# A change to a kernel

A Trainium2 kernel in raw Bass. Each change is traced through the code before it is run; then its result is given, and at the end why.

## The inputs

From the reference program:

~~~python
kernel_name = 'mk_adaln_ffn_d2_seqx_r4_35e4f6'
~~~

The reference program's inputs, by name, type and shape:

~~~text
x: float32 [8, 256, 1024]
itok_B_1_14: int32 [8]
itok_B_1_7: int32 [8]
L0_cond_weight: float32 [16, 1024, 1024]
L0_ffn_gamma: float32 [1024]
L0_ffn_beta: float32 [1024]
L0_ffn_w1: float32 [1024, 1024]
L0_ffn_b1: float32 [1024]
L0_ffn_w3: float32 [1024, 1024]
L0_ffn_b3: float32 [1024]
L1_cond_weight: float32 [1024, 1024]
L1_cond_bias: float32 [1024]
L1_cond_lora_a_weights: float32 [8, 16, 1024]
L1_cond_lora_b_weights: float32 [8, 1024, 16]
L1_cond_scaling_factors: float32 [8]
L1_ffn_W_res: float32 [16, 1024]
L1_ffn_W_pre: float32 [4, 1024]
L1_ffn_W_post: float32 [4, 1024]
L1_ffn_H_res_base: float32 [4, 4]
L1_ffn_H_pre_base: float32 [4]
L1_ffn_H_post_base: float32 [4]
L1_ffn_gate: float32 [1]
L1_ffn_W_branch: float32 [256, 256]
~~~

## The kernel

This version passes the check below. Parts that the changes do not touch are left out, as marked.

~~~python
from contextlib import ExitStack
import concourse.bass as bass
from concourse import mybir
F32 = mybir.dt.float32
F32R = mybir.dt.float32r
BF16 = mybir.dt.bfloat16
F16 = mybir.dt.float16
I32 = mybir.dt.int32
ALU = mybir.AluOpType
ACT = mybir.ActivationFunctionType
AX = mybir.AxisListType
P = 128
# ... lines 13 to 20 left out
def adaln_ffn(nc, x_tok, x_tr, cond_w, ids_cond, ids_lora, gamma, beta, w1, b1, w3, b3, base_w, base_w_nat,
              lora_a, lora_bt, lora_b_nat, bias_row, bias_col, scaling, head_w, head_base, gate, branch_w, out):
    NB, _, NTOK, D = x_tok.shape
# ... lines 24 to 26 left out
    NT = NB * NTOK
    H2 = D // 2
    NA, RANK = lora_bt.shape[0], lora_bt.shape[1]
    NS = 4
    C = D // NS
# ... lines 32 to 55 left out
    def wait(eng, sem, n):
        if isinstance(n, int) and n <= 0:
            return
        eng.wait_ge(sem, n)
    with ExitStack() as ctx:
# ... lines 61 to 89 left out
        def sem(name):
            return ctx.enter_context(nc.semaphore(name))
        PS = ctx.enter_context(nc.psum_tensor("PS", [P, 8, H2], F32))
# ... lines 93 to 161 left out
        wbst = sb("wbst", [P, 2, C], F32)
        wb_hi = sb("wb_hi", [P, 2, C], F32R)
        wb_lo = sb("wb_lo", [P, 2, C], F32R)
        fbuf = sb("fbuf", [P, S], F32)
        a_st = sb("a_st", [P, KC, RANK], F32)
        xp = [sb(f"xp{t}", [P, C], F32) for t in range(NTOK)]
# ... lines 168 to 170 left out
        sq = sb("sq", [P, D], F32)
# ... lines 172 to 174 left out
        hp = sb("hp", [P, NT, 2, NS], F32)
# ... lines 176 to 185 left out
        my = [sb(f"my{i}", [P, NS, C], F32) for i in range(MIX)]
        mr = [sb(f"mr{i}", [P, NS, C], F32) for i in range(MIX)]
# ... lines 188 to 191 left out
        br = sb("br", [P, NB, NTOK * C], F32)
# ... lines 193 to 196 left out
        hs = [sb(f"hs{g}", [P, NS, GROUP, NS], F32) for g in range(2)]
        rest.close()
        part_w.close()
        ny = [sb_in(ctx, f"ny{i}", [P, NS, C], F32) for i in range(LAST)]
        nr = [sb_in(ctx, f"nr{i}", [P, NS, C], F32) for i in range(LAST)]
        vec_ld, bias_ld, ids_ld, ones_set = sem("vec_ld"), sem("bias_ld"), sem("ids_ld"), sem("ones_set")
        high = [sem(f"high{i}") for i in range(PAIRS - 1)]
        low = [sem(f"low{i}") for i in range(PAIRS - 1)]
        id_zero, id_set, id16_set = sem("id_zero"), sem("id_set"), sem("id16_set")
        misc_ld, wb_split, b_set, b_ld = sem("misc_ld"), sem("wb_split"), sem("b_set"), sem("b_ld")
        st_ld = [sem(f"st_ld{i}") for i in range(ST)]
        st_max, st_inv, st_q, st_T, st_ev = sem("st_max"), sem("st_inv"), sem("st_q"), sem("st_T"), sem("st_ev")
        diag_set, sc_mm, sc_ev = sem("diag_set"), sem("sc_mm"), sem("sc_ev")
        v_mm, v_sb, v_T, v_hi, v_lo = sem("v_mm"), sem("v_sb"), sem("v_T"), sem("v_hi"), sem("v_lo")
        c_mm, c_sb, c_st = sem("c_mm"), sem("c_sb"), sem("c_st")
        wld = [sem(f"wld{i}") for i in range(PAIRS)]
        first_ld = sem("first_ld")
        whi_done, wlo_done, l0_pair, l0_evac = sem("whi_done"), sem("wlo_done"), sem("l0_pair"), sem("l0_evac")
        ln_stat = sem("ln_stat")
        ln_step, ln_sqrt, q1_done, q2_done = sem("ln_step"), sem("ln_sqrt"), sem("q1_done"), sem("q2_done")
        t1_done, e1_done, m1_done, o1_done = sem("t1_done"), sem("e1_done"), sem("m1_done"), sem("o1_done")
        t3_done, e3_done, m3_done, o3_done = sem("t3_done"), sem("e3_done"), sem("m3_done"), sem("o3_done")
        g_pre, g_act, g_step = sem("g_pre"), sem("g_act"), sem("g_step")
        xr_ld, xb3_done, x1_done = sem("xr_ld"), sem("xb3_done"), sem("x1_done")
        x1_st = [sem(f"x1_st{t}") for t in range(NTOK)]
        x1n_ld = [sem(f"x1n_ld{t}") for t in range(NTOK)]
        xt_done, xh_done, xl_done = sem("xt_done"), sem("xh_done"), sem("xl_done")
        a_ld, a_hi, a_lo, e_ld, e_hi, all_ld = sem("a_ld"), sem("a_hi"), sem("a_lo"), sem("e_ld"), sem("e_hi"), sem("all_ld")
# ... lines 225 to 231 stand in the diff
        sk_step, sk_exp = [sem(f"sk_step{i}") for i in range(CHAINS)], sem("sk_exp")
        k_step = [sem(f"k_step{i}") for i in range(CHAINS)]
        my_ld = [sem(f"my_ld{i}") for i in range(MIX)]
        o_st = [sem(f"o_st{i}") for i in range(MIX)]
        sel_set, mask_set = sem("sel_set"), sem("mask_set")
        hs_mm, hs_step, post_done, blk_done = sem("hs_mm"), sem("hs_sb"), sem("post_done"), sem("blk_done")
        pm_done, pm_ev, nblk_done, fm_done = sem("pm_done"), sem("pm_ev"), sem("nblk_done"), sem("fm_done")
        nx_ld = [sem(f"nx_ld{i}") for i in range(LAST)]
        ny_ld = [sem(f"ny_ld{i}") for i in range(LAST)]
        f_add, ablk_done = sem("f_add"), sem("ablk_done")
        n_st = sem("n_st")
        b_zero, pblk_done = sem("b_zero"), sem("pblk_done")
        gate_step, gate_exp = sem("gate_step"), sem("gate_exp")
        block = ctx.enter_context(nc.Block())
        B_LOADS = 6
        NW = 2 * KC
        NST = 3 * KC
        LN_OPS = 10
        def ln_sq(s, t):
            return (gbuf if s == 0 else x1buf)[t]
        G_OPS = 3
        HD_OPS = 14
# ... lines 254 to 261 stand in the diff
        def xp_bank(b):
            return T_BANK + 1 if b == NB - 2 else LG_BANK
        def chain_res(c):
            return hres[c // 2][:, c % 2 * HG:(c % 2 + 1) * HG]
        @block.sync
        def _(sp):
            sp.dma_start(ids[0:1, 0, :], ids_cond).then_inc(ids_ld, 16)
            sp.dma_start(ids[0:1, 1, :], ids_lora).then_inc(ids_ld, 16)
            def load_w(s, pr):
                load_w_only(s, pr)
                load_x(s, pr)
            def load_x(s, pr):
                xs = x_tr[s:s + 1, :, 2 * pr:2 * pr + 2, :].rearrange("a p c n -> (a p) c n")
                sp.dma_start(x_raw[pr][:, :, :], xs).then_inc(wld[pr], 16)
            def load_w_only(s, pr):
                a = sp.value_load(ids[0:1, 0, bass.ds(s, 1)], min_val=0, max_val=cond_w.shape[0] - 1)
                if s == GUEST:
                    sp.wait_ge(wlo_done, pr + 1)
                else:
                    wait(sp, l0_pair, (s - 1) * PAIRS + pr + 1)
                src = cond_w[bass.ds(a, 1), :, 2 * pr:2 * pr + 2, :].rearrange("a p c n -> (a p) c n")
                sp.dma_start(w_raw[pr][:, :, :], src).then_inc(wld[pr], 16)
            def load_base(pr):
                sp.wait_ge(l0_pair, (GUEST - 1) * PAIRS + pr + 1)
                sp.dma_start(w_raw[pr][:, :, :], base_w[:, 2 * pr:2 * pr + 2, :]).then_inc(wld[pr], 16)
            def load_stage(m):
                sp.dma_start(stage[m][:, :], (w1, w3)[m // KC][m % KC]).then_inc(st_ld[m], 16)
            def load_nat(c):
                sp.wait_ge(st_T, c + 1)
# ... lines 291 to 312 left out
            def load_xres(s):
                wait(sp, x1_done, NTOK * s)
# ... lines 315 to 374 left out
            def store_heads():
                sp.wait_ge(c_sb, 2)
                sp.dma_start(c_dram.rearrange("a r n -> (a r) n"), csb[:, 0, :]).then_inc(c_st, 16)
                sp.dma_start(cb_dram, csb[0:1, 1, :]).then_inc(c_st, 16)
            for s in range(2, NB - 1):
                if s == 2:
                    store_rows()
                if s == HEADS_3:
                    store_heads()
                    load_heads()
                if s + 1 == GUEST:
                    step_a_base(s)
                else:
                    step_a(s)
            def load_x1n(b, t):
                sp.wait_ge(x1_st[t], b * 16 + 16)
                wait(sp, xt_done, b * 4 + (2 * t - 2))
                sp.dma_start(x1n[t][:, :], x1_dram[bass.ds(NTOK * b + t, 1), :, :].rearrange("a p n -> (a p) n")
                             ).then_inc(x1n_ld[t], 16)
            def load_lora(b):
                a = sp.value_load(ids[0:1, 1, bass.ds(b, 1)], min_val=0, max_val=NA - 1)
                wait(sp, a_lo, b)
                sp.dma_start(a_st[:, :, :], lora_a[bass.ds(a, 1), :, :, :].rearrange("a p c r -> (a p) c r")).then_inc(a_ld, 16)
                wait(sp, e_hi, b)
                sp.dma_start(estage[32:32 + RANK, :], low_dram[RANK * b:RANK * (b + 1), :]).then_inc(e_ld, 16)
                for r in (0, 64):
                    sp.dma_start(estage[r:r + RANK, 0:D], lora_bt[bass.ds(a, 1), :, :].rearrange("a r n -> (a r) n")).then_inc(e_ld, 16)
                    sp.dma_start(estage[r:r + RANK, D:D + NH], c_dram[bass.ds(a, 1), :, :].rearrange("a r n -> (a r) n")).then_inc(e_ld, 16)
# ... lines 403 to 409 stand in the diff
                if not first:
                    store_y(b - 1)
                if not last:
                    for t in range(NTOK):
                        load_x1n(b + 1, t)
                    load_lora(b + 1)
            store_x1(NB - 3, 0)
            store_x1(NB - 3, 1)
            load_xres(NB - 2)
            sp.wait_ge(l0_pair, PAIRS * NB - 1)
            for t in range(NTOK):
                load_x1n(0, t)
            store_x1(NB - 2, 0)
            store_x1(NB - 2, 1)
            load_xres(NB - 1)
            for t in range(NTOK):
                load_x1n(1, t)
            sp.wait_ge(b_set, 1)
            sp.wait_ge(all_st, 64)
            sp.dma_start(estage[32 + RANK:33 + RANK, :], low_dram[NB * RANK:NB * RANK + 1, :]).then_inc(b_ld, 16)
            for r in (RANK, 64 + RANK):
                sp.dma_start(estage[r:r + 1, 0:D], bias_row).then_inc(b_ld, 16)
                sp.dma_start(estage[r:r + 1, D:D + NH], cb_dram).then_inc(b_ld, 16)
            sp.dma_start(wbst[:, :, :], branch_w).then_inc(b_ld, 16)
            load_lora(0)
            store_x1(NB - 1, 0)
            store_x1(NB - 1, 1)
            load_lora(1)
# ... lines 438 to 481 left out
        def _(pool):
# ... lines 483 to 487 left out
            for w in range(2):
                pool.wait_ge(st_inv, KC * (w + 1))
                for c in range(KC):
                    ins = nc.gpsimd.tensor_scalar(x1buf[w][:, c * P:(c + 1) * P], ident[:, :],
                                                  wsc[:, 1, KC * w + c:KC * w + c + 1], None, ALU.mult)
                ins.then_inc(diag_set, 1)
            def split_lo(pr):
                pool.wait_ge(whi_done, pr + 1)
                nc.gpsimd.tensor_tensor(w_lo[pr][:, :, :], w_raw[pr][:, :, :], w_hi[pr][:, :, :],
                                        ALU.subtract).then_inc(wlo_done, 1)
            def add_b3(s):
                pool.wait_ge(xr_ld, 16 * (s + 1))
                for t in range(NTOK):
                    nc.gpsimd.tensor_tensor(xres[:, t, :], xres[:, t, :], vecs[:, V_B3, :], ALU.add).then_inc(xb3_done, 1)
            pool.wait_ge(bias_ld, 16 * 2)
            for s in range(GUEST - 2):
                add_b3(s)
            split_lo(0)
            split_lo(1)
            split_lo(2)
            add_b3(GUEST - 2)
            split_lo(3)
            for s in range(GUEST - 1, NB):
                add_b3(s)
            def lora_lo(b):
                pool.wait_ge(a_hi, b + 1)
                nc.gpsimd.tensor_tensor(av_lo[:, :, 0:RANK], a_st[:, :, :], av_hi[:, :, 0:RANK],
                                        ALU.subtract).then_inc(a_lo, 1)
            pool.wait_ge(l0_pair, PAIRS * NB)
            pool.wait_ge(m1_done, 4 * NB)
            nc.gpsimd.memset(estage[:, :], 0.0)
            nc.gpsimd.memset(e_scale[:, :], 1.0)
            nc.gpsimd.memset(es[:, :].bitcast(F32), 0.0)
            nc.gpsimd.memset(ls[:, :].bitcast(F32), 0.0).then_inc(b_zero, 1)
# ... lines 522 to 540 stand in the diff
                if k >= BLK:
                    pool.wait_ge(pm_done, unit(k - BLK) + 1)
                nc.gpsimd.tensor_tensor(blk[k % BLK][:, :, :, :],
# ... lines 544 to 552 stand in the diff
        def _(act):
            def split_hi(pr):
                act.wait_ge(wld[pr], pair_loads(GUEST - 1, pr) + 16)
                if pr == PAIRS - 1:
                    act.wait_ge(all_st, 64)
                nc.scalar.activation(w_hi[pr][:, :, :], w_raw[pr][:, :, :], ACT.Copy).then_inc(whi_done, 1)
            def evac_stage(m):
                wq = (w1q, w3q)[m // KC]
                act.wait_ge(st_T, m + 1)
                nc.scalar.activation(wq[:, :, (m % KC) * P:(m % KC + 1) * P],
                                     PS[:, stage_bank(m), :].bitcast(F16).rearrange("p (c n) -> p c n", c=KC),
                                     ACT.Identity, bias=round_c[:, 1:2]).then_inc(st_ev, 1)
            def evac_scales(w, v):
                act.wait_ge(sc_mm, w + 1)
                nc.scalar.activation(vecs[:, v, :].rearrange("p (b n) -> p b n", b=2), PS[:, O_BANK:O_BANK + 2, :],
                                     ACT.Copy).then_inc(sc_ev, 1)
            def evac_l0(s, t):
                act.wait_ge(l0_pair, PAIRS * (s + 1))
                wait(act, t1_done, NTOK * (s - 1) + t + 1)
                nc.scalar.activation(hbuf[t][:, :].rearrange("p (b n) -> p b n", b=2), PS[:, 2 * t:2 * t + 2, :],
                                     ACT.Copy, accum_out=lnst[:, t, 1:2]).then_inc(l0_evac, 1)
            def statistics(s, t):
                j = NTOK * s + t
                act.wait_ge(l0_evac, j + 1)
                nc.scalar.activation(lnst[:, t, 0:1], lnst[:, t, 1:2], ACT.Copy, scale=-1.0 / D).then_inc(ln_stat, 1)
                act.wait_ge(ln_stat, 2 * j + 1)
                wait(act, x1_st[t], 16 * (s - 1))
                nc.scalar.activation(ln_sq(s, t)[:, :], hbuf[t][:, :], ACT.Square, bias=lnst[:, t, 0:1],
                                     accum_out=lnst[:, t, 10:11]).then_inc(ln_stat, 1)
# ... lines 582 to 596 left out
            def evac_T(s, t, which):
                done, ev = (t1_done, e1_done) if which == 1 else (t3_done, e3_done)
                if which == 1:
                    wait(act, m3_done, 4 * (s - 1) + 2 * t + 2)
# ... lines 601 to 675 left out
            def evac_xT(b, t):
                for h in range(2):
                    act.wait_ge(xt_done, 4 * b + 2 * t + h + 1)
                    wait(act, l1_done, 4 * (b - 1) + 2 * t + 2)
# ... lines 680 to 725 left out
                    return
                if s == GUEST - 1:
                    split_hi(2)
                gelu(s - 1, 1)
                ln_root(s, 0)
                quant2(s - 1, 1)
                statistics(s, 1)
            for s in range(2, NB):
                step_a(s)
            def lora_hi(b):
                act.wait_ge(a_ld, 16 * (b + 1))
                wait(act, ll_done, b)
                nc.scalar.activation(av_hi[:, :, 0:RANK], a_st[:, :, :], ACT.Copy).then_inc(a_hi, 1)
            def stack_hi(b):
                act.wait_ge(e_ld, 16 * 7 * (b + 1))
                wait(act, l1_done, 4 * b)
                wait(act, lg_done, b)
                nc.scalar.activation(es[0:LZ, :], estage[:, :], ACT.Copy, scale=e_scale[:, 0:1]).then_inc(e_hi, 1)
            def evac_ll(b):
                act.wait_ge(ll_done, b + 1)
                nc.scalar.activation(fbuf[:, :], PS[:, LL_BANK, 0:S], ACT.Copy)
                nc.scalar.activation(ls[0:RANK, :], PS[0:RANK, LL_BANK, 0:S], ACT.Copy)
                nc.scalar.activation(ls[32:32 + RANK, :], PS[0:RANK, LL_BANK, 0:S], ACT.Copy).then_inc(f_done, 1)
            def evac_y(b, t):
                for h in range(2):
                    act.wait_ge(l1_done, 4 * b + 2 * t + h + 1)
                    wait(act, y_st[t], 16 * b)
                    nc.scalar.activation(y[t][:, h * H2:(h + 1) * H2], PS[:, 2 * t + h, :], ACT.Copy).then_inc(y_ev, 1)
# ... lines 754 to 759 stand in the diff
                act.wait_ge(l1_done, 4 * b + 2 * t + h + 1)
                act.wait_ge(y_st[t], 16 * b)
# ... lines 762 to 767 stand in the diff
                nc.scalar.activation(hd[:, 2, :], hd[:, 1, :], ACT.Sqrt).then_inc(hd_sqrt, 1)
            def head_exp(b):
                act.wait_ge(hd_step, HD_OPS * b + (12 if b == NB - 1 else 11))
                nc.scalar.activation(hp[:, NTOK * b:NTOK * (b + 1), :, :], sm[:, :, :, :], ACT.Exp).then_inc(hd_exp, 1)
            def evac_branch(b):
                act.wait_ge(br_done, b + 1)
                nc.scalar.activation(br[:, b, :], PS[:, LL_BANK, 0:NTOK * C], ACT.Copy).then_inc(br_ev, 1)
            def selectors():
                for r in range(NS):
                    ins = nc.scalar.activation(sel[:, :, r], ident[:, :], ACT.Copy)
                ins.then_inc(sel_set, 1)
            def evac_xp(b):
                act.wait_ge(xpT_done, b + 1)
                wait(act, br_done, b)
                nc.scalar.activation(xpT_hi[:, :, :, :], PS[:, xp_bank(b), :].rearrange("p (t c n) -> p t c n", t=NTOK, c=2),
                                     ACT.Copy).then_inc(xph_done, 1)
            ln_root(NB - 1, 0)
            evac_T(NB - 2, 0, 3)
            gelu(NB - 2, 1)
            quant1(NB - 1, 0)
            quant2(NB - 2, 1)
            evac_T(NB - 2, 1, 3)
            ln_root(NB - 1, 1)
            evac_T(NB - 1, 0, 1)
            quant1(NB - 1, 1)
            evac_T(NB - 1, 1, 1)
            gelu(NB - 1, 0)
            quant2(NB - 1, 0)
# ... lines 796 to 849 left out
            def post_block(n, tile):
                wait(act, pm_done, n - 1)
                for q in range(NS):
                    ins = nc.scalar.activation(post[n % 2][:, :, q], ident[:, :], ACT.Copy, scale=hp[:, tile, 1, q:q + 1])
# ... lines 854 to 916 left out
        def _(pe):
            pe.wait_ge(id_set, 1)
            def l0(s, pr):
# ... lines 920 to 925 left out
                def bank_free(c, t, h):
                    if pr == 0 and c == 0 and h == 0:
                        wait(pe, l0_evac, NTOK * (s - 1) + t + 1)
                if parted(s, pr):
                    xh, wh = x_high(s, pr), w_high(s, pr)
                    for c in range(2):
                        for t in range(NTOK):
                            for h in range(2):
                                bank_free(c, t, h)
                                for xx, ws in ((xh, wh), (xh, w_low[pr]), (x_low[pr], wh)):
                                    mm = pe.matmul(PS[:, 2 * t + h, :], xx[:, c, t * P:(t + 1) * P],
                                                   ws[:, c, h * H2:(h + 1) * H2],
# ... lines 938 to 941 left out
                for c in range(2):
                    if s == 0 and pr == 0 and c == 1:
                        pe.wait_ge(wld[0], pair_loads(0, 0))
                    for t in range(NTOK):
                        for h in range(2):
                            bank_free(c, t, h)
                            mm = pe.matmul(PS[:, 2 * t + h, :], x_raw[pr][:, c, t * P:(t + 1) * P],
                                           w_raw[pr][:, c, h * H2:(h + 1) * H2],
# ... lines 950 to 956 left out
            def stage_T(m):
                pe.wait_ge(st_q, m + 1)
                if m < KC:
                    wait(pe, st_ev, m - 4 + 1)
# ... lines 961 to 971 left out
            def spread_scales(w):
# ... lines 973 to 975 left out
                for h in range(2):
                    mm = pe.matmul(PS[:, O_BANK + h, :], ones[:, :], x1buf[w][:, h * H2:(h + 1) * H2], start=True, stop=True)
# ... lines 978 to 991 left out
            def o_bank_free(s, t, which, h):
# ... lines 993 to 996 left out
                elif which == 1:
                    wait(pe, o3_done, 4 * (s - 1) + 2 + h + 1)
# ... lines 999 to 1005 left out
            def product(s, t, which):
# ... lines 1007 to 1011 left out
                for h in range(2):
                    o_bank_free(s, t, which, h)
                    for c in range(KC):
                        mm = pe.matmul(PS[:, O_BANK + h, :], qT[t][:, c, :], wq[:, c, h * H2:(h + 1) * H2],
# ... lines 1016 to 1040 left out
            def composites_1():
                pe.wait_ge(misc_ld, 4 * 16)
                pe.wait_ge(o1_done, 4 * HEADS_1)
                for c in range(KC):
                    pe.wait_ge(st_ld[c], 16 * 2)
                    for h in range(2):
                        mm = pe.matmul(PS[0:NH, O_BANK + h, :], w24[:, c, :], stage[c][:, h * H2:(h + 1) * H2],
# ... lines 1048 to 1112 left out
                        mm = pe.matmul(PS[:, LL_BANK, 0:S], a[:, c, :], xx[:, c, :],
                                       start=(i == 0 and c == 0), stop=(i == 2 and c == KC - 1))
                mm.then_inc(ll_done, 1)
            def base(b, t, h, part=range(KC)):
                if isinstance(b, int) and b == 0:
                    pe.wait_ge(l0_evac, NTOK * (NB - 1) + t + 1)
                else:
                    pe.wait_ge(y_ev, b * 4 + (2 * t + h - 3))
                pe.wait_ge(xl_done, 4 * b + 2 * t + 2)
                for c in part:
                    for xx, ws in ((xT_hi, w_hi), (xT_hi, w_lo), (xT_lo, w_hi)):
                        pe.matmul(PS[:, 2 * t + h, :], xx[:, c, t * P:(t + 1) * P],
                                  ws[c // 2][:, c % 2, h * H2:(h + 1) * H2],
                                  start=(c == 0 and xx is xT_hi and ws is w_hi), stop=False)
            def low_rank(b, t, h):
                pe.wait_ge(ls_done, b + 1)
                pe.wait_ge(e_hi, b + 1)
                pe.matmul(PS[:, 2 * t + h, :], ls[:, t * P:(t + 1) * P], es[:, h * H2:(h + 1) * H2],
                          start=False, stop=True).then_inc(l1_done, 1)
            def heads(b):
                wait(pe, xpl_done, min(b, NB - 2))
                for t in range(NTOK):
                    pe.matmul(PS[:, LG_BANK, t * NH:(t + 1) * NH], fbuf[:, t * P:(t + 1) * P], ident[:, VC:VC + NH],
                              start=True, stop=False)
                    mm = pe.matmul(PS[:, LG_BANK, t * NH:(t + 1) * NH], ls[:, t * P:(t + 1) * P], es[:, D:D + NH],
                                   start=False, stop=True)
                mm.then_inc(lg_done, 1)
            def branch_transposes(b):
# ... lines 1141 to 1147 stand in the diff
                tr.then_inc(xpT_done, 1)
            def branch(b):
                pe.wait_ge(wb_split, 2)
                pe.wait_ge(xpl_done, b + 1)
                for t in range(NTOK):
                    for c in range(2):
                        for xx, ws in ((xpT_hi, wb_hi), (xpT_hi, wb_lo), (xpT_lo, wb_hi)):
                            mm = pe.matmul(PS[:, LL_BANK, t * C:(t + 1) * C], xx[:, t, c, :], ws[:, c, :],
                                           start=(c == 0 and xx is xpT_hi and ws is wb_hi), stop=(c == 1 and xx is xpT_lo))
                mm.then_inc(br_done, 1)
            def select(c):
                pe.wait_ge(sel_set, 1)
                pe.wait_ge(sk_step[c], SK_OPS)
                if c < 2:
                    pe.wait_ge(xl_done, 4 * NB)
                elif c == 2:
                    pe.wait_ge(br_ev, NB)
                else:
                    pe.wait_ge(xpl_done, NB)
                w = HG * NR
                for j in range(NS):
                    mm = pe.matmul(PS[:, SEL_BANK + c, j * w:(j + 1) * w],
                                   sel[:, j * TQ:(j + 1) * TQ, :].rearrange("p t q -> p (t q)"),
                                   chain_res(c).rearrange("p t q r -> p (t q r)"), start=True, stop=True)
                mm.then_inc(hs_mm, 1)
            def step_b(b, last=False):
                base(b, 0, 0)
                low_and_heads(b)
# ... lines 1176 to 1226 left out
            def region(n, j):
                b = 2 * (n % 2)
                return PS[:, b + j // 2, (j % 2) * C:(j % 2 + 1) * C]
            def rest_part(n, tile, xs, done):
# ... lines 1231 to 1240 left out
                for j in range(NS):
                    mm = pe.matmul(region(n, j), pt[:, j * P:(j + 1) * P],
                                   br[:, tile // NTOK, (tile % NTOK) * C:(tile % NTOK + 1) * C], start=False, stop=(done and j % 2 == 1))
# ... lines 1244 to 1314 left out
        def _(dve):
# ... lines 1316 to 1321 left out
            def quantise_stage(m):
# ... lines 1323 to 1326 left out
                for u in (m, m + 1):
                    dve.wait_ge(st_max, 2 * m + 1 + u - m)
                    nc.vector.tensor_scalar(wsc[:, 1, u:u + 1], wsc[:, 0, u:u + 1], 1.0 / QMAX, Q_FLOOR,
                                            ALU.mult, ALU.max).then_inc(st_max, 1)
# ... lines 1331 to 1333 left out
                for u in (m, m + 1):
                    dve.wait_ge(st_inv, u + 1)
                    nc.vector.tensor_scalar(stage[u][:, :], stage[u][:, :], wsc[:, 2, u:u + 1], ROUND,
                                            ALU.mult, ALU.add).then_inc(st_q, 1)
            def centre(s, t):
                h = hbuf[t]
                dve.wait_ge(ln_stat, 2 * (NTOK * s + t + 1))
                nc.vector.tensor_scalar(lnst[:, t, 2:3], lnst[:, t, 10:11], 1.0 / D, LN_EPS, ALU.mult, ALU.add).then_inc(ln_step, 1)
                nc.vector.scalar_tensor_tensor(out=h[:, :], in0=h[:, :], scalar=lnst[:, t, 0:1], in1=vecs[:, V_GAMMA, :],
                                               op0=ALU.add, op1=ALU.mult).then_inc(ln_step, 1)
            def normalise(s, t):
# ... lines 1345 to 1349 left out
                nc.vector.tensor_scalar(lnst[:, t, 5:6], lnst[:, t, 4:5], lnst[:, t, 4:5], lnst[:, t, 2:3],
                                        ALU.mult, ALU.mult).then_inc(ln_step, 1)
                dve.wait_ge(ln_step, k + 4)
                nc.vector.tensor_scalar(lnst[:, t, 5:6], lnst[:, t, 5:6], -0.5, 1.5, ALU.mult, ALU.add).then_inc(ln_step, 1)
                dve.wait_ge(ln_step, k + 5)
                nc.vector.tensor_scalar(lnst[:, t, 6:7], lnst[:, t, 5:6], lnst[:, t, 4:5], None, ALU.mult).then_inc(ln_step, 1)
                dve.wait_ge(ln_step, k + 6)
                nc.vector.scalar_tensor_tensor(out=h[:, :], in0=h[:, :], scalar=lnst[:, t, 6:7], in1=vecs[:, V_BETA, :],
                                               op0=ALU.mult, op1=ALU.add).then_inc(ln_step, 1)
# ... lines 1359 to 1361 left out
                nc.vector.tensor_scalar(lnst[:, t, 8:9], lnst[:, t, 7:8], 1.0 / QMAX, Q_FLOOR,
                                        ALU.mult, ALU.max).then_inc(ln_step, 1)
# ... lines 1364 to 1368 left out
            def scale_w1(s, t):
                j = NTOK * s + t
                g = gbuf[t]
                wait(dve, t3_done, NTOK * (s - 1) + t + 1)
                for h in range(2):
                    dve.wait_ge(m1_done, 2 * j + h + 1)
                    nc.vector.scalar_tensor_tensor(out=g[:, h * H2:(h + 1) * H2], in0=PS[:, O_BANK + h, :],
                                                   scalar=lnst[:, t, 8:9], in1=vecs[:, V_SW1, h * H2:(h + 1) * H2],
                                                   op0=ALU.mult, op1=ALU.mult).then_inc(o1_done, 1)
                dve.wait_ge(o1_done, 2 * j + 2)
                nc.vector.tensor_tensor(g[:, :], g[:, :], vecs[:, V_B1, :], ALU.add).then_inc(g_pre, 1)
            def range_w1(s, t):
# ... lines 1381 to 1385 left out
                nc.vector.tensor_scalar(q2st[:, t, 1:2], q2st[:, t, 0:1], 1.0 / QMAX, Q_FLOOR,
                                        ALU.mult, ALU.max).then_inc(g_step, 1)
# ... lines 1388 to 1392 left out
            def finish_w3(s, t):
                j = NTOK * s + t
                wait(dve, x1_st[t], 16 * s)
                for h in range(2):
                    dve.wait_ge(m3_done, 2 * j + h + 1)
                    nc.vector.scalar_tensor_tensor(out=x1buf[t][:, h * H2:(h + 1) * H2], in0=PS[:, O_BANK + h, :],
                                                   scalar=q2st[:, t, 1:2], in1=vecs[:, V_SW3, h * H2:(h + 1) * H2],
                                                   op0=ALU.mult, op1=ALU.mult).then_inc(o3_done, 1)
                dve.wait_ge(o3_done, 2 * j + 2)
                dve.wait_ge(xb3_done, j + 1)
                nc.vector.tensor_tensor(x1buf[t][:, :], x1buf[t][:, :], xres[:, t, :], ALU.add).then_inc(x1_done, 1)
# ... lines 1404 to 1425 left out
            def rows_low():
                dve.wait_ge(all_high, 2)
                nc.vector.scalar_tensor_tensor(out=all_in[:, :], in0=all_in[:, :], scalar=all_scale[:, 0:1],
                                               in1=all_hi[:, :], op0=ALU.mult, op1=ALU.subtract).then_inc(all_low, 1)
                nc.vector.tensor_tensor(one_in[:, :], one_in[:, :], one_hi[:, :], ALU.subtract).then_inc(all_low, 1)
            def gate_first():
                dve.wait_ge(misc_ld, 4 * 16)
                nc.vector.tensor_scalar(gate_c[:, 1:2], gate_c[:, 0:1], -1.0, None, ALU.mult).then_inc(gate_step, 1)
            def gate_rest():
                dve.wait_ge(gate_exp, 1)
                nc.vector.tensor_scalar(gate_c[:, 1:2], gate_c[:, 2:3], 1.0, None, ALU.add).then_inc(gate_step, 1)
# ... lines 1437 to 1439 left out
                nc.vector.tensor_scalar(gate_c[:, 3:4], gate_c[:, 2:3], -1.0, 1.0, ALU.mult, ALU.add).then_inc(gate_step, 1)
# ... lines 1441 to 1451 left out
            def step_a(s):
# ... lines 1453 to 1467 left out
                if s == HEADS_3:
                    dve.wait_ge(all_high, 4)
                    nc.vector.scalar_tensor_tensor(out=heads_in[:, :], in0=heads_in[:, :], scalar=all_scale[:, 0:1],
                                                   in1=heads_hi[:, :], op0=ALU.mult, op1=ALU.subtract).then_inc(all_low, 1)
# ... lines 1472 to 1482 left out
            def logits(b):
                k = HD_OPS * b
                n = [0]
                def link(ins):
                    n[0] += 1
                    ins.then_inc(hd_step, 1)
                    dve.wait_ge(hd_step, k + n[0])
                if b < NB - 1:
                    dve.wait_ge(ss_done, NTOK * (b + 1))
                    nc.vector.tensor_scalar(hd[:, 1, :], hd[:, 0, :], 1.0 / D, RMS_EPS, ALU.mult, ALU.add).then_inc(hd_step, 1)
                    n[0] += 1
                else:
                    dve.wait_ge(ss_done, NTOK * b + 3)
                    link(nc.vector.tensor_scalar(hd[:, 1, :], hd[:, 0, :], 1.0 / D, RMS_EPS, ALU.mult, ALU.add))
                    dve.wait_ge(ss_done, NTOK * b + 4)
                    nc.vector.scalar_tensor_tensor(out=hd[:, 1, :], in0=hd[:, 7, :], scalar=1.0 / D, in1=hd[:, 1, :],
                                                   op0=ALU.mult, op1=ALU.add).then_inc(hd_step, 1)
                    n[0] += 1
                dve.wait_ge(hd_sqrt, b + 1)
                link(nc.vector.reciprocal(hd[:, 3, :], hd[:, 2, :]))
                link(nc.vector.tensor_tensor(hd[:, 4, :], hd[:, 3, :], hd[:, 3, :], ALU.mult))
                link(nc.vector.tensor_tensor(hd[:, 4, :], hd[:, 4, :], hd[:, 1, :], ALU.mult))
                link(nc.vector.tensor_scalar(hd[:, 4, :], hd[:, 4, :], -0.5, 1.5, ALU.mult, ALU.add))
                link(nc.vector.tensor_tensor(hd[:, 5, :], hd[:, 4, :], hd[:, 3, :], ALU.mult))
                dve.wait_ge(lg_done, b + 1)
                for t in range(NTOK):
                    nc.vector.scalar_tensor_tensor(out=hz[:, t, :], in0=PS[:, LG_BANK, t * NH:(t + 1) * NH],
                                                   scalar=hd[:, 5, t:t + 1], in1=hbase[:, :],
                                                   op0=ALU.mult, op1=ALU.add).then_inc(hd_step, 1)
                n[0] += 2
                dve.wait_ge(hd_step, k + n[0])
                nc.vector.tensor_copy(zall[:, NTOK * b:NTOK * (b + 1), :], hz[:, :, :]).then_inc(hd_step, 1)
                n[0] += 1
                return n, link
            def part_maxima(b, n, link):
                hl = hz[:, :, NR:NH].rearrange("p t (k i) -> p t k i", k=2)
                link(nc.vector.tensor_reduce(smr[:, 0, :].rearrange("p (t k) -> p t k", t=NTOK), hl, AX.X, ALU.max))
                nc.vector.tensor_tensor(sm[:, :, :, :], hl, smr[:, 0, :].rearrange("p (t k i) -> p t k i", t=NTOK, i=1)
                                        .to_broadcast([P, NTOK, 2, NS]), ALU.subtract).then_inc(hd_step, 1)
                n[0] += 1
            def part_sums(b, n, link):
                dve.wait_ge(hd_exp, b + 1)
                hb = hp[:, NTOK * b:NTOK * (b + 1), :, :]
                link(nc.vector.tensor_reduce(smr[:, 1, :].rearrange("p (t k) -> p t k", t=NTOK), hb, AX.X, ALU.add))
                link(nc.vector.reciprocal(smr[:, 2, :], smr[:, 1, :]))
                link(nc.vector.tensor_tensor(hb, hb, smr[:, 2, :].rearrange("p (t k i) -> p t k i", t=NTOK, i=1)
                                             .to_broadcast([P, NTOK, 2, NS]), ALU.mult))
                assert n[0] == HD_OPS + (b == NB - 1)
            def softmaxes(b):
                n, link = logits(b)
                part_maxima(b, n, link)
# ... lines 1534 to 1547 stand in the diff
                                        xpT_hi[:, :, :, :], ALU.subtract).then_inc(xpl_done, 1)
            lo_xT(0, 0)
            centre(NB - 1, 0)
            lo_xT(0, 1)
            scale_w1(NB - 2, 1)
            normalise(NB - 1, 0)
            range_w1(NB - 2, 1)
            finish_w3(NB - 2, 0)
            centre(NB - 1, 1)
            finish_w3(NB - 2, 1)
            normalise(NB - 1, 1)
            scale_w1(NB - 1, 0)
            range_w1(NB - 1, 0)
            scale_w1(NB - 1, 1)
            range_w1(NB - 1, 1)
            finish_w3(NB - 1, 0)
            finish_w3(NB - 1, 1)
            dve.wait_ge(wb_split, 1)
            nc.vector.tensor_tensor(wb_lo[:, :, :], wbst[:, :, :], wb_hi[:, :, :], ALU.subtract).then_inc(wb_split, 1)
            def rows(v, n):
                return v.rearrange("p t (i o) -> p t i o", o=1).to_broadcast([P, n, NS, NS])
            def cols(v, n):
                return v.rearrange("p t (o j) -> p t o j", o=1).to_broadcast([P, n, NS, NS])
            def sinkhorn_start(c, between):
                part = slice(c % 2 * HG, (c % 2 + 1) * HG)
                z = zall[:, c * HG:(c + 1) * HG, 0:NR].rearrange("p t (i j) -> p t i j", i=NS)
                hr, sz, s0, s1 = chain_res(c), skz[:, part], ska[:, 0, part], ska[:, 1, part]
                def sk_link(ins, n):
                    ins.then_inc(sk_step[c], 1)
# ... lines 1577 to 1581 left out
                sk_link(nc.vector.tensor_reduce(s0, hr, AX.X, ALU.add), 3)
                between(1)
                dve.wait_ge(sk_exp, 3 * c + 2)
                sk_link(nc.vector.scalar_tensor_tensor(out=sz, in0=sz, scalar=INV_TAU,
                                                       in1=rows(s1, HG), op0=ALU.mult, op1=ALU.subtract), 4)
# ... lines 1587 to 1590 left out
                sk_link(nc.vector.tensor_reduce(s0, hr.rearrange("p t i j -> p t j i"), AX.X, ALU.add), 7)
                sk_link(nc.vector.reciprocal(s1, s0), 8)
                nc.vector.tensor_tensor(kmat[c][:, :, :, :], hr, cols(s1, HG), ALU.mult).then_inc(k_step[c], 1)
                nc.vector.tensor_tensor(kmat_t[c][:, :, :, :].rearrange("p t j i -> p t i j"), hr, cols(s1, HG),
                                        ALU.mult).then_inc(k_step[c], 1)
                nc.vector.memset(kb[c][:, :, :], 1.0).then_inc(k_step[c], 1)
            done = [0] * CHAINS
            def half(chains, row, beside=None):
                mat, vec, new = (kmat, kb, ka) if row else (kmat_t, ka, kb)
                at = [3 + K_OPS * done[c] + (0 if row else 3) for c in chains]
                for c, k in zip(chains, at):
                    dve.wait_ge(k_step[c], k)
                    nc.vector.tensor_tensor(kprod[c][:, :, :, :], mat[c][:, :, :, :], cols(vec[c][:, :, :], HG),
                                            ALU.mult).then_inc(k_step[c], 1)
                if beside:
                    beside(0 if row else 2)
                for c, k in zip(chains, at):
                    dve.wait_ge(k_step[c], k + 1)
                    nc.vector.tensor_reduce(ksum[c][:, :, :], kprod[c][:, :, :, :], AX.X, ALU.add).then_inc(k_step[c], 1)
# ... lines 1610 to 1620 left out
            def finish_part(c, i):
                hr = chain_res(c)
                if i == 0:
                    assert done[c] == SINKHORN - 1
                    dve.wait_ge(k_step[c], 3 + K_OPS * (SINKHORN - 1))
                    nc.vector.tensor_tensor(hr.rearrange("p t i j -> p t j i"), kprod[c][:, :, :, :], rows(kb[c][:, :, :], HG),
                                            ALU.mult).then_inc(sk_step[c], 1)
                elif i == 1:
                    dve.wait_ge(sk_step[c], 9)
                    nc.vector.tensor_scalar(hr, hr, gate_c[:, 2:3], None, ALU.mult).then_inc(sk_step[c], 1)
                elif i == 2:
                    dve.wait_ge(sk_step[c], 10)
                    diag = hr.rearrange("p t i j -> p t (i j)")[:, :, 0:NR:NS + 1]
                    nc.vector.tensor_scalar(diag, diag, gate_c[:, 3:4], None, ALU.add).then_inc(sk_step[c], 1)
# ... lines 1635 to 1639 left out
            def step_b(b, first=False, last=False):
                def share(i):
                    if b in SHARES:
                        iterations(SHARES[b][i], *((0,) if b < 4 else (0, 1) if b < 6 else (1, 2)))
                    elif b == NB - 2:
                        if i < 2 and FIRST_REST[i]:
                            iterations(FIRST_REST[i], 0, 1)
                            if done[0] == SINKHORN - 1:
                                sinkhorn_finish(0)
                        iterations(SECOND_SHARES[i], 1, 2)
# ... lines 1650 to 1663 left out
                gather(b)
                share(3)
            def pick_part(c, i):
                own = hsr[:, 0, :, :, :].rearrange("p j m r -> p (j m) r")
                m = NS * HG * NS
                if i == 0:
                    dve.wait_ge(mask_set, 2)
                    dve.wait_ge(hs_mm, c + 1)
                    wait(dve, hs_step, 2 * c)
                    nc.vector.tensor_tensor(own, PS[:, SEL_BANK + c, 0:m * NS].rearrange("p (m r) -> p m r", r=NS),
                                            mask_r[:, :].rearrange("p (m r) -> p m r", m=1).to_broadcast([P, m, NS]),
                                            ALU.mult).then_inc(hs_step, 1)
                elif i == 1:
                    dve.wait_ge(hs_step, 2 * c + 1)
                    nc.vector.tensor_reduce(hs[c // 2][:, :, c % 2 * HG:(c % 2 + 1) * HG, :],
                                            own.rearrange("p (j t q) r -> p j t q r", j=NS, q=NS), AX.X, ALU.add).then_inc(hs_step, 1)
# ... lines 1680 to 1691 left out
            dve.wait_ge(hd_step, HD_OPS * (NB - 1) + head_n[0])
# ... lines 1693 to 1712 left out
            def last_block(i):
                dve.wait_ge(pm_done, unit(GROUP + i) + 1)
                nc.vector.tensor_tensor(last_blk(i)[:, :, :, :],
                                        mask[:, :].rearrange("p (a t o) -> p a t o", a=1, o=1).to_broadcast([P, NS, TQ, NS]),
                                        hs[1][:, :, LAST + i, :].rearrange("p j (o q) -> p j o q", o=1).to_broadcast([P, NS, TQ, NS]), ALU.mult).then_inc(nblk_done, 1)
            def last_add(i):
                if i == LAST - 1:
                    for h in range(2):
                        dve.wait_ge(fm_done, LAST + h)
                        nc.vector.tensor_tensor(nr[i][:, 2 * h:2 * h + 2, :].rearrange("p j c -> p (j c)"),
                                                PS[:, 2 * (i % 2) + h, :],
                                                nr[i][:, 2 * h:2 * h + 2, :].rearrange("p j c -> p (j c)"), ALU.add).then_inc(f_add, 1)
                    return
                dve.wait_ge(fm_done, i + 1)
                nc.vector.tensor_tensor(nr[i][:, :, :].rearrange("p (b j) c -> p b (j c)", b=2),
                                        PS[:, 2 * (i % 2):2 * (i % 2) + 2, :],
                                        nr[i][:, :, :].rearrange("p (b j) c -> p b (j c)", b=2), ALU.add).then_inc(f_add, 1)
# ... lines 1730 to 1787 left out
~~~

## The check

Each version is built for the chip and then run in the instruction-level simulator with its race detector on. The run must end, and the outputs must be finite and agree with the reference within bounds. A version can fail by a data race, a semaphore race, a deadlock, NaN or inf, wrong values, a read of memory that it has not written, or a refusal by the build. The simulator fills memory that was never written with NaN and refuses most reads of bytes that still belong to an earlier tile.

## Change 1, to the kernel above

~~~diff
--- before.py
+++ after.py
@@ -225,7 +225,8 @@
         all_high, all_low, all_st = sem("all_high"), sem("all_low"), sem("all_st")
         ll_done, f_done, ls_done = sem("ll_done"), sem("f_done"), sem("ls_done")
         l1_done, lg_done, y_ev, ss_done = sem("l1_done"), sem("lg_done"), sem("y_ev"), sem("ss_done")
-        hd_step, hd_sqrt, hd_exp, xp_step = sem("hd_step"), sem("hd_sqrt"), sem("hd_exp"), sem("xp_step")
+        hd_step, hd_sqrt, hd_exp = sem("hd_step"), sem("hd_sqrt"), sem("hd_exp")
+        xp_at = [sem(f"xp_at{t}") for t in range(NTOK)]
         xpT_done, xph_done, xpl_done, br_done = sem("xpT_done"), sem("xph_done"), sem("xpl_done"), sem("br_done")
         br_ev = sem("br_ev")
         y_st = [sem(f"y_st{t}") for t in range(NTOK)]
@@ -254,8 +255,8 @@
         K_OPS = 6
         SK_OPS = 11
         STARTS = {2: 0, 4: 1, 6: 2}
-        SHARES = {2: (1, 3, 3, 3), 3: (3, 3, 3, 3), 4: (2, 3, 3, 3), 5: (3, 3, 3, 3), 7: (4, 3, 3, 0)}
-        FIRST_REST, SECOND_SHARES = (1, 3), (0, 0, 3, 3)
+        SHARES = {2: (2, 3, 3, 3), 3: (3, 3, 3, 4), 4: (2, 3, 3, 4), 5: (3, 3, 3, 3), 7: (4, 3, 3, 0)}
+        FIRST_REST, SECOND_SHARES = (2, 0), (0, 2, 4, 4)
         WARM_ITERS, WARM_LAST = 3, 40
         def unit(k):
             return k if k < 2 else k + 2 if k < GROUP else k + LAST
@@ -403,7 +404,7 @@
                     sp.dma_start(e_scale[r:r + RANK, :], scaling[bass.ds(a, 1), :].to_broadcast([RANK, 1])).then_inc(e_ld, 16)
             def store_y(b):
                 for t in range(NTOK):
-                    sp.wait_ge(xp_step, 8 * b + 7 + t)
+                    sp.wait_ge(xp_at[t], NS * (b + 1))
                     sp.dma_start(y_dram[bass.ds(NTOK * b + t, 1), :, :].rearrange("a p n -> (a p) n"), y[t][:, :]
                                  ).then_inc(y_st[t], 16)
             def step_b(b, first=False, last=False):
@@ -522,19 +523,19 @@
             pool.wait_ge(b_zero, 1)
             nc.gpsimd.memset(ls[0:32, :].bitcast(F32), 1.0)
             nc.gpsimd.memset(ls[32:64, :].bitcast(F32), 1.0).then_inc(b_set, 1)
-            def last_gather(b):
-                pool.wait_ge(hd_step, HD_OPS * (b + 1) + 1)
-                pool.wait_ge(xpT_done, b)
+            def gather(b, tiles):
+                pool.wait_ge(hd_step, HD_OPS * (b + 1) + (b == NB - 1))
+                wait(pool, xpT_done, b)
                 prod = sq[:, :].rearrange("p (r c) -> p r c", r=NS)
-                for t in range(NTOK):
+                for t in tiles:
                     nc.gpsimd.tensor_tensor(prod, y[t][:, :].rearrange("p (r c) -> p r c", r=NS),
                                             hp[:, NTOK * b + t, 0, :].rearrange("p (r o) -> p r o", o=1).to_broadcast([P, NS, C]),
-                                            ALU.mult).then_inc(xp_step, 1)
-                    pool.wait_ge(xp_step, 8 * b + 3 * t + 1)
-                    nc.gpsimd.tensor_tensor(sq[:, 0:H2], sq[:, 0:H2], sq[:, H2:D], ALU.add).then_inc(xp_step, 1)
-                    pool.wait_ge(xp_step, 8 * b + 3 * t + 2)
-                    nc.gpsimd.tensor_tensor(xp[t][:, :], sq[:, 0:C], sq[:, C:H2], ALU.add).then_inc(xp_step, 1 + 2 * t)
-                    pool.wait_ge(xp_step, 8 * b + 3 + 5 * t)
+                                            ALU.mult).then_inc(xp_at[t], 1)
+                    pool.wait_ge(xp_at[t], NS * b + 1)
+                    nc.gpsimd.tensor_tensor(sq[:, 0:H2], sq[:, 0:H2], sq[:, H2:D], ALU.add).then_inc(xp_at[t], 1)
+                    pool.wait_ge(xp_at[t], NS * b + 2)
+                    nc.gpsimd.tensor_tensor(xp[t][:, :], sq[:, 0:C], sq[:, C:H2], ALU.add).then_inc(xp_at[t], NS - 2)
+                    pool.wait_ge(xp_at[t], NS * (b + 1))
             def mix_block(k):
                 pool.wait_ge(mask_set, 1)
                 pool.wait_ge(hs_step, 2 * (k // HG + 1))
@@ -544,9 +545,11 @@
                                         mask[:, :].rearrange("p (a t o) -> p a t o", a=1, o=1).to_broadcast([P, NS, TQ, NS]),
                                         hs[k // GROUP][:, :, k % GROUP, :].rearrange("p j (o q) -> p j o q", o=1).to_broadcast([P, NS, TQ, NS]),
                                         ALU.mult).then_inc(pblk_done, 1)
-            for b in range(NB):
-                lora_lo(b)
-            last_gather(NB - 1)
+            lora_lo(0)
+            for b in range(NB - 1):
+                lora_lo(b + 1)
+                gather(b, (1,))
+            gather(NB - 1, range(NTOK))
             for k in BY_POOL:
                 mix_block(k)
         @block.scalar
@@ -754,6 +757,7 @@
             def square_half(b, t, h):
                 act.wait_ge(l1_done, 4 * b + 2 * t + h + 1)
                 act.wait_ge(ss_done, NTOK * b + t * (h + 1))
+                act.wait_ge(xp_at[1], NS * b)
                 nc.scalar.activation(sq[:, h * H2:(h + 1) * H2], PS[:, 2 * t + h, :], ACT.Square,
                                      accum_out=hd[:, 7 * h, t:t + 1]).then_inc(ss_done, 1)
             def evac_y_half(b, t, h):
@@ -762,6 +766,7 @@
                 nc.scalar.activation(y[t][:, h * H2:(h + 1) * H2], PS[:, 2 * t + h, :], ACT.Copy).then_inc(y_ev, 1)
             def square(b, t):
                 act.wait_ge(y_ev, 4 * b + 2 * t + 2)
+                wait(act, xp_at[1], NS * b)
                 nc.scalar.activation(sq[:, :], y[t][:, :], ACT.Square, accum_out=hd[:, 0, t:t + 1]).then_inc(ss_done, 1)
             def head_root(b):
                 act.wait_ge(hd_step, HD_OPS * b + (2 if b == NB - 1 else 1))
@@ -1141,7 +1146,7 @@
                 if b == NB - 2:
                     pe.wait_ge(xl_done, 4 * NB)
                 for t in range(NTOK):
-                    pe.wait_ge(xp_step, 8 * b + 7 + t)
+                    pe.wait_ge(xp_at[t], NS * (b + 1))
                     for c in range(2):
                         tr = pe.transpose(PS[:, xp_bank(b), (2 * t + c) * P:(2 * t + c + 1) * P], xp[t][:, c * P:(c + 1) * P],
                                           ident[:, :])
@@ -1534,14 +1539,12 @@
                 part_sums(b, n, link)
             def gather(b):
                 wait(dve, xpT_done, b)
-                for t in range(NTOK):
-                    nc.vector.tensor_scalar(xp[t][:, :], y[t][:, 0:C], hp[:, NTOK * b + t, 0, 0:1], None, ALU.mult).then_inc(xp_step, 1)
+                nc.vector.tensor_scalar(xp[0][:, :], y[0][:, 0:C], hp[:, NTOK * b, 0, 0:1], None, ALU.mult).then_inc(xp_at[0], 1)
                 for r in range(1, NS):
-                    for t in range(NTOK):
-                        dve.wait_ge(xp_step, 8 * b + 2 * r + t - 1)
-                        nc.vector.scalar_tensor_tensor(out=xp[t][:, :], in0=y[t][:, r * C:(r + 1) * C],
-                                                       scalar=hp[:, NTOK * b + t, 0, r:r + 1], in1=xp[t][:, :],
-                                                       op0=ALU.mult, op1=ALU.add).then_inc(xp_step, 1)
+                    dve.wait_ge(xp_at[0], NS * b + r)
+                    nc.vector.scalar_tensor_tensor(out=xp[0][:, :], in0=y[0][:, r * C:(r + 1) * C],
+                                                   scalar=hp[:, NTOK * b, 0, r:r + 1], in1=xp[0][:, :],
+                                                   op0=ALU.mult, op1=ALU.add).then_inc(xp_at[0], 1)
             def lo_xp(b):
                 dve.wait_ge(xph_done, b + 1)
                 nc.vector.tensor_tensor(xpT_lo[:, :, :, :], PS[:, xp_bank(b), :].rearrange("p (t c n) -> p t c n", t=NTOK, c=2),
~~~

### Trace

1. Hunks in order.
- Semaphores: `xp_step` becomes `xp_at[0]`, `xp_at[1]`.
- Schedule: `SHARES`, `FIRST_REST`, `SECOND_SHARES` get new numbers.
- `store_y` waits on `xp_at[t]`.
- Pool: `last_gather` becomes `gather(b, tiles)`, using `sq`, `y`, `hp`, `xp`. It runs on tile 1 for every b below NB-1 and on both tiles at the end, interleaved with `lora_lo`.
- ScalarE: `square` and `square_half` gain a wait on `xp_at[1]`.
- PE: the transposes wait on `xp_at[t]`.
- VectorE: `gather(b)` handles tile 0 only.

2. Semaphore counts. `SHARES` ends at 7, `STARTS` at 6, and b == NB-2 is handled apart with 6 missing from `SHARES`, so NB = 8. NS = 4. VectorE gives `xp_at[0]` one increment for r=0 and three for r=1..3: b=0 ends at 4, b=3 at 16, b=6 at 28. Inside, r waits `NS * b + r`; at b=0 that is 1, 2, 3, each the value left by the previous op. Pool gives `xp_at[1]` 1, 1 and `NS - 2` = 2, with waits 4b+1, 4b+2, 4b+4. The last gather takes both to 32. `store_y(b)` and the transposes wait for 4(b+1), so the counts agree.

3. Can two engines' increments of `xp_at[0]` mix? Pool touches it only at b=7, after `wait(pool, xpT_done, b)` with b=7. The seventh `xpT_done` comes from transposes(6), which waited `xp_at[0]` >= 28, so VectorE's last increment has landed. `xp_at[1]` is Pool's alone. No mixing.

4. Does Pool read finished `hp`? For b<7, `logits` makes 1 + 5 + 2 + 1 = 9 increments, `part_maxima` 2, `part_sums` 3: 14 = `HD_OPS`. The wait `HD_OPS * (b + 1)` is 14, 56, 98 for b=0, 3, 6, and the last increment is the multiply that writes `hp`. For b=7 there is one more op, and `(b == NB - 1)` adds it. The value belongs to that multiply.

5. `sq` is now shared by ScalarE and Pool on every trip. Pool's write at b follows `hd_step` 14(b+1), which follows VectorE's `wait_ge(ss_done, NTOK * (b + 1))`; both squares of b are complete. The reverse: `square(b+1, t)` waits `xp_at[1]` >= 4(b+1), the increment of Pool's final add, the last reader of `sq`. For b=0 the helper skips a zero wait, and nothing has gathered yet. `square_half(7, ...)` waits 28, gather(6). Both directions are ordered.

6. Pool against itself. The product fills `sq`, then `sq[:, 0:H2]` adds `sq[:, H2:D]`, then `xp` = `sq[:, 0:C]` + `sq[:, C:H2]`: (r0+r2)+(r1+r3), the same sum. A wait stands between each pair, and the final wait protects `sq` for the next tile. All operands are in SBUF and F32, so no PSUM operand reaches GpSimd.

7. `y[1]`: `square(b,1)` waited `y_ev` 4b+4, and Pool follows it through `ss_done` and `hd_step`. The overwrite `evac_y(b+1,1)` waits `y_st[1]` 16(b+1), whose store waits `xp_at[1]` 4(b+1). Tile 0 has the same chain through `xp_at[0]`. `xp[t]` is rewritten only after `xpT_done` b, on both engines. At b=7 the half evacuations feed Pool under the same `hd_step` value as before.

8. Does the new ScalarE wait close a cycle? `square(b+1, 0)` needs Pool's gather(b), which needs `head_exp(b)` and `lora_hi(b+1)`. ScalarE's own `y_ev` count for b+1 needs `evac_y(b+1,0)`. That needs `y_st[0]` of b, hence softmax(b), so `head_exp(b)` is queued earlier. It also needs `l1_done` of b+1, hence the low-rank product of b+1, so `lora_hi(b+1)` is earlier too. On SP, `load_lora(b+1)` follows `store_y(b-1)`, which needs only gather(b-1). Neither route closes a cycle.

9. One ordering is new: transposes(b) now need gather(b) on Pool, queued behind `lora_lo(b+1)`, hence behind `lora_hi(b+1)` on ScalarE. If `evac_xp(b)` stood before `lora_hi(b+1)` there, the queues would lock. The step body of ScalarE is among the omitted lines. `heads(b+1)` waits `xpl_done` `min(b+1, NB - 2)` but follows the low product of b+1 by the name `low_and_heads`; the printed lines show no cycle.

10. `xp` and `sq` may reuse bytes of earlier phases. Pool has itself waited `l0_pair` and `m1_done`, and `hd_step` places it behind all VectorE work of the first phase printed before it. ScalarE's squares already wrote `sq`. No earlier access is left unordered in print.

11. Iteration counts of chain 0. Before: 10+12+11+12 = 45, then 1+3 = 49. After: 11+13+12+12 = 48, then 2 = 50. `sinkhorn_finish(0)` runs only when `done[0] == SINKHORN - 1`. `SINKHORN` is omitted, and so is `iterations`. If `iterations` never drops a finished chain, the old total fixes `SINKHORN - 1` at 49, the new count steps from 48 to 50, the finish is skipped and `select(0)` waits on `sk_step[0]` for ever. If it stops a chain at its limit, chain 0 halts at 49 in share 0 and finishes once, since `FIRST_REST[1]` is 0. Unequal chain totals (`iterations(..., 1, 2)`) and the dynamic test suggest such a limit, but no printed line shows it.

12. Chain 2 now gets 2 iterations at share 1 of b=6, where it had none. It needs `sinkhorn_start(2)` first. For b=2, `SHARES` already gave share 0 a nonzero count with chain 0 starting in that step, and likewise chain 1 at b=4. A start in the same place precedes share 1.

13. Weighing. The new semaphores, the `sq` handover and the `y` stores are ordered on every printed path. The riskiest new access is Pool's overwrite of `sq` between ScalarE squares, closed by `wait(act, xp_at[1], NS * b)` and the `hd_step` wait. The remaining danger is a hang from 50 against 49, or from the queue position in step 9; both hang on omitted lines. The forecast is a pass, with a deadlock as the main alternative.

Verdict before the run: it passes the check (chance of passing: 66 in 100).

### Result

The version deadlocked.

~~~text
DeadlockException: Deadlock detected!
simulate(): machine quiescent with 30 timeline(s) still parked — deadlock:
  core 0 I-1304: parked on SemWait { wait: SyncWait { sync_type: semaphore, id: 236, ant_name: Some("pm_ev"), wait_mode: sem_ge_imm, wait_value: Some(1), wait_reg: None }, receive_overhead_ns: 0 }
  core 0 I-1521: parked on SemWait { wait: SyncWait { sync_type: semaphore, id: 232, ant_name: Some("hs_sb"), wait_mode: sem_ge_imm, wait_value: Some(2), wait_reg: None }, receive_overhead_ns: 35 }
  core 0 I-2438: parked on SemWait { wait: SyncWait { sync_type: semaphore, id: 232, ant_name: Some("hs_sb"), wait_mode: sem_ge_imm, wait_value: Some(2), wait_reg: None }, receive_overhead_ns: 8 }
[cut]
~~~

## Trying a fix

Step 11 names this fault, on its branch without a clamp. `hs_sb` at 2 needs `pick_part(0, 1)`, hence `select(0)`, likely parked on `sk_step[0]` in the cut part; `pm_ev` at 1 likely follows. Removing one chain-0-only iteration from `SHARES[2]` supplies 49 and leaves chain 1 alone.

~~~diff
--- before.py
+++ after.py
@@ -256,5 +256,5 @@
         SK_OPS = 11
         STARTS = {2: 0, 4: 1, 6: 2}
-        SHARES = {2: (2, 3, 3, 3), 3: (3, 3, 3, 4), 4: (2, 3, 3, 4), 5: (3, 3, 3, 3), 7: (4, 3, 3, 0)}
+        SHARES = {2: (1, 3, 3, 3), 3: (3, 3, 3, 4), 4: (2, 3, 3, 4), 5: (3, 3, 3, 3), 7: (4, 3, 3, 0)}
         FIRST_REST, SECOND_SHARES = (2, 0), (0, 2, 4, 4)
         WARM_ITERS, WARM_LAST = 3, 40
~~~

Chain 0 now counts 10 + 13 + 12 + 12 = 47, and `FIRST_REST[0]` takes it to 49, where `sinkhorn_finish(0)` is called as in the passing version. Chains 1 and 2 keep the totals with which the failing version built. The risk is the omitted tail: it must complete chain 1 from 46 and chain 2 from 20, and a race in the new `sq` handover may have been hidden. A pass is the likelier outcome. Chance of passing: 84 in 100.

The patched version passed the check.

The run confirms that one iteration fewer for chain 0 cures the deadlock; the patched version was not run on a chip. No order is added. It gives up the change's extra iteration in share 0 of b = 2. The forecast's "as in the passing version" holds for the count 49, not the place: `FIRST_REST` (1, 3) reached it at share 1 of b = 6, not share 0. The omitted tail was a guess. The value 49 is inferred from the passing totals, since the lines of `SINKHORN` and `iterations` are left out; the printed messages show the waits on `hs_sb` and `pm_ev`, not the one on `sk_step[0]`.

## Why change 1 failed

The deciding rule comes from the code: `if done[0] == SINKHORN - 1` is an equality test on a running count, so the count has to stand on that value when the test is made. Before the change `FIRST_REST` (1, 3) took chain 0 from 45 through 46 to 49 and the second test held. A chip would hang too, since no instruction would supply the missing increments; the Trainium skill's page on debugging hangs lists unsatisfiable semaphore waits as a cause.

The trace in hindsight. Step 11 had the right arithmetic and the right failure. It then leaned towards a cap inside `iterations` that nothing printed shows, and took the "dynamic test" as a hint of one. The test selects the share at which the finish is issued, if it is issued at all. With a cap at 49 the failing version would have finished chain 0, and the runs speak against that: taking away one iteration was enough to pass.

Step 13 demoted this to an alternative and forecast a pass. Unequal totals for chains 1 and 2 were no evidence for a cap: in the patched version they stand at 46 and 20 after the printed shares, below 49, so those chains are likely completed in omitted lines.

The queue position doubted in step 9 is unchanged in the patched version, which did not deadlock. The semaphore counts of steps 2 to 4 recount correctly.

To carry over. When a change redistributes iteration counts over a schedule and a finish is issued by an equality test, sum each chain's shares up to the test, before and after. If the new running count stands on the stopping value at none of the tests, whether it skips it or falls short, treat the missing finish and its waits as the leading forecast unless a printed line caps the count.
